# A change to a kernel

A Trainium2 kernel in Tile. Each change is traced through the code before it is run; then its result is given, and at the end why.

## The inputs

The reference program's inputs, by name, type and shape:

~~~text
x: float32 [64, 128, 160]
ctx_2048: float32 [64, 77, 256]
fside_S_0: float32 [128]
L0_xattn_to_q_w: float32 [160, 160]
L0_xattn_to_k_w: float32 [256, 160]
L0_xattn_to_v_w: float32 [256, 160]
L0_xattn_to_k_object_w: float32 [256, 160]
L0_xattn_to_v_object_w: float32 [256, 160]
L0_xattn_to_k_others_w: float32 [256, 160]
L0_xattn_to_v_others_w: float32 [256, 160]
L0_xattn_to_k_ip_w: float32 [256, 160]
L0_xattn_to_v_ip_w: float32 [256, 160]
L0_xattn_to_out_w: float32 [160, 160]
L0_xattn_to_out_b: float32 [160]
L1_xattn_Wq: float32 [160, 160]
L1_xattn_Wk: float32 [256, 160]
L1_xattn_Wv: float32 [256, 160]
L1_xattn_Wk_ip: float32 [256, 160]
L1_xattn_Wv_ip: float32 [256, 160]
L1_xattn_Wout: float32 [160, 160]
L1_xattn_bout: float32 [160]
L2_xattn_Wq: float32 [160, 160]
L2_xattn_Wk: float32 [160, 256]
L2_xattn_Wv: float32 [160, 256]
L2_xattn_Wk_ip: float32 [160, 256]
L2_xattn_Wv_ip: float32 [160, 256]
L2_xattn_Wo: float32 [160, 160]
L2_xattn_bo: float32 [160]
L3_xattn_W_q: float32 [160, 160]
L3_xattn_W_k: float32 [256, 160]
L3_xattn_W_v: float32 [256, 160]
L3_xattn_W_k_ip: float32 [256, 160]
L3_xattn_W_v_ip: float32 [256, 160]
L3_xattn_W_out: float32 [160, 160]
L3_xattn_b_out: float32 [160]
~~~

## The kernel

This version passes the check below. Parts that the changes do not touch are left out, as marked.

~~~python
import math
from contextlib import ExitStack
import numpy as np
import concourse.bass as bass
import concourse.tile as tile
from concourse import mybir
from concourse._compat import with_exitstack
F32 = mybir.dt.float32
F16 = mybir.dt.float16
AF = mybir.ActivationFunctionType
ALU = mybir.AluOpType
AX = mybir.AxisListType
PSUM = bass.MemoryType.PSUM
DRAM = bass.MemoryType.DRAM
H, D, C = 20, 8, 160
S, T, CE = 128, 77, 256
NIP, TT = 4, 73
NG, GH = 7, 3
GW = GH * T
SCALE = 1.0 / math.sqrt(D)
MROW = 96
KST = MROW + H
G = 4
NSTR = 2
OFFSET = 30
PSB = {"A": 2, "B": 2, "M": 2}
ACT_K = ()
NQ = G * S
TOK = G * T
SHUF = [24 + r // D if r < 24 else (r if r < 27 else 24) for r in range(32)]
def nheads(g):
    return min(GH, H - GH * g)
def tile_off(g, i):
    return 0 if i == 0 else nheads(g) * T - 128
def host_consts():
    kmask = np.zeros((72, GH), np.float32)
    for r in range(72):
# ... lines 38 to 68 left out
def xattn_kernel(ctx: ExitStack, tc: tile.TileContext, a: dict, out: bass.AP, layers=(0, 1, 2, 3)):
    nc = tc.nc
    x, ctx_t = a["x"], a["ctx_2048"]
    B = x.shape[0]
    NGRP = B // G
    NBT = min(B, 32)
    NA = B // NBT
    pools = {}
    def pool(name, bufs=1, space=None):
        kw = {"space": space} if space is not None else {}
        return ctx.enter_context(tc.tile_pool(name=name, bufs=bufs, **kw))
    cst = pool("cst")
    dram = pool("dram", 1, DRAM)
    psum = pool("psum", 2, PSUM)
    pvp = pool("pvp", 1, PSUM)
    ring = pool("ring")
    pro = ctx.enter_context(ExitStack())
    w = pro.enter_context(tc.tile_pool(name="wpro", bufs=2))
    def ps(tag, shape, dt=F32, name="m"):
        return psum.tile(shape, dt, name="ps_" + name, tag=tag, bufs=PSB[tag])
    def ct(name, shape, dt=F32):
        return cst.tile(shape, dt, name=name, tag=name)
# ... lines 91 to 105 left out
    kblks, vblks, qss, pvs = [], [], [], []
    for i in range(NSTR):
        kb = ring.tile([128, G, NG, GW], F16, name=f"kb{i}", tag=f"kb{i}")
        for b in range(G):
            (nc.gpsimd if b % 2 else nc.vector).memset(kb[:, b], 0.0)
            nc.sync.dma_start(kb[MROW:KST, b], a["c_kind"])
        kblks.append(kb)
        vb = ring.tile([128, G, NG, 2, 32], F32, name=f"vb{i}", tag=f"vb{i}")
        for b in range(G):
            nc.sync.dma_start(vb[:, b].rearrange("p a b c -> p (a b c)"), a["c_vinit"])
        vblks.append(vb)
        q_ = ring.tile([128, NG, NQ], F16, name=f"qs{i}", tag=f"qs{i}")
        nc.gpsimd.memset(q_, 0.0)
        qss.append(q_)
    for i in range(2):
        p_ = pvp.tile([128, 2, 2, S], F32, name=f"pv{i}", tag=f"pv{i}")
        nc.vector.memset(p_, 1.0)
        pvs.append(p_)
    NP3 = 1
    phis, plos, mvs = [], [], []
    for i in range(NP3):
        ph = ring.tile([128, H, S], F16, name=f"ph{i}", tag=f"ph{i}")
        pl = ring.tile([128, H, S], F16, name=f"pl{i}", tag=f"pl{i}")
        nc.gpsimd.memset(ph, 0.0)
        nc.gpsimd.memset(pl, 0.0)
        phis.append(ph)
        plos.append(pl)
    for i in range(2):
        mh = ring.tile([128, H, 86], F16, name=f"mh{i}", tag=f"mh{i}")
        ml = ring.tile([128, H, 86], F16, name=f"ml{i}", tag=f"ml{i}")
        nc.sync.dma_start(mh.rearrange("p a b -> p (a b)"), a["c_mv1"])
        nc.gpsimd.memset(ml, 0.0)
        mvs.append((mh, ml))
    def load_w(W, transposed):
        kin = W.shape[1] if transposed else W.shape[0]
        nch = (kin + 127) // 128
        dst = w.tile([128, 2, C], F32, name="wld", tag="wld")
        if not transposed:
            for c in range(nch):
                n = min(128, kin - c * 128)
                nc.sync.dma_start(dst[:n, c, :], W[c * 128:c * 128 + n, :])
            return dst
        src = w.tile([128, 2, CE], F32, name="wsrc", tag="wsrc", bufs=1)
        nc.sync.dma_start(src[:, 0, :kin], W[0:128, :])
        nc.sync.dma_start(src[:32, 1, :kin], W[128:160, :])
        for c in range(nch):
            n = min(128, kin - c * 128)
            p_ = ps("M", [128, C])
            nc.tensor.transpose(p_[:n, 0:128], src[:, 0, c * 128:c * 128 + n], ident)
            nc.tensor.transpose(p_[:n, 128:160], src[:32, 1, c * 128:c * 128 + n], ident[:32, :32])
            nc.vector.tensor_copy(dst[:n, c, :], p_[:n])
        return dst
# ... lines 158 to 166 left out
    for t_ in (wqh, wql, wqr):
# ... lines 168 to 177 left out
    bias3 = ct("bias3", [S, C])
    def padq(t_, l, rows):
        return t_[rows, l, 0:6, 0:24], t_[rows, l, 6, 0:16]
    def gsplit(ap):
        return ap[:, 0:144].rearrange("p (g r) -> p g r", r=24), ap[:, 144:160]
    for l in (3, 0, 1, 2):
# ... lines 184 to 193 left out
        for k_, src_ in enumerate((r0, r1)):
# ... lines 195 to 212 left out
        else:
            src = w.tile([128, 2, CE], F32, name="wsrc", tag="wsrc", bufs=1)
# ... lines 215 to 218 left out
                p_ = ps("M", [128, C])
# ... lines 220 to 223 left out
    ipnT = [ct(f"ipnT{i}", [128, 2, NA, 128], F16) for i in range(2)]
    kipd = [dram.tile([C + 8, B, NIP], F16, name=f"kipd{i}", tag=f"kipd{i}") for i in range(2)]
    vipd = dram.tile([NA, NIP, NBT, C], F32, name="vipd", tag="vipd")
    ipT = [w.tile([128, 2, NA, 128], F16, name=f"ipT{i}", bufs=1) for i in range(2)]
    if 3 in layers:
        wkip = load_w(a["L3_xattn_W_k_ip"], False)
        wvip = load_w(a["L3_xattn_W_v_ip"], False)
        wkiph = w.tile([128, 2, C], F16, name="wkiph", bufs=1)
        wkipl = w.tile([128, 2, C], F16, name="wkipl", bufs=1)
        wviph = w.tile([128, 2, C], F16, name="wviph", bufs=1)
        wvipl = w.tile([128, 2, C], F16, name="wvipl", bufs=1)
        for s_, h_, l_ in ((wkip, wkiph, wkipl), (wvip, wviph, wvipl)):
            nc.scalar.copy(h_, s_)
            nc.vector.tensor_tensor(l_, s_, h_, ALU.subtract)
        NT = NIP * NBT
# ... lines 239 to 241 left out
        for ai in range(NA):
            ip = w.tile([128, CE], F32, name="ip", bufs=1)
            for n in range(NIP):
                nc.sync.dma_start(ip[n * NBT:(n + 1) * NBT, :], ctx_t[ai * NBT:(ai + 1) * NBT, TT + n, :])
            sq = w.tile([128, CE], F32, name="ipsq", bufs=1)
            nc.vector.tensor_tensor(sq[:NT], ip[:NT], ip[:NT], ALU.mult)
            ss = w.tile([128, 1], F32, name="ipss", bufs=1)
# ... lines 249 to 253 left out
            rr = w.tile([128, 1], F32, name="iprr", bufs=1)
            nc.vector.reciprocal(rr[:NT], ss[:NT])
            ipn = w.tile([128, CE], F32, name="ipn", bufs=1)
            nc.vector.tensor_scalar(ipn[:NT], ip[:NT], rr[:NT], None, ALU.mult)
            for src_, dst_ in ((ip, ipT), (ipn, ipnT)):
                h_ = w.tile([128, 2, CE], F16, name="iphl", bufs=1)
# ... lines 260 to 262 left out
                    p_ = ps("M", [128, 2, 128], F16)
# ... lines 264 to 266 left out
        for m0, mn in ((0, 128), (128, 32)):
            p_ = ps("M", [128, NA, 128])
# ... lines 269 to 273 left out
            kh = w.tile([128, NA, NBT, NIP], F16, name="kiph", bufs=1)
            kl = w.tile([128, NA, NBT, NIP], F16, name="kipl", bufs=1)
# ... lines 276 to 284 left out
        for ai in range(NA):
            p_ = ps("M", [128, C])
# ... lines 287 to 291 left out
            vv = w.tile([128, C], F32, name="vipsb", bufs=1)
            nc.vector.tensor_copy(vv[:NT], p_[:NT])
            nc.sync.dma_start(vipd[ai].rearrange("n b c -> (n b) c"), vv[:NT])
    pro.close()
    w = pool("w", 2)
    NDR = NSTR + 1
    kds = [[dram.tile([4 * C + 8, TOK], F16, name=f"kd{i}_{k}", tag=f"kd{i}_{k}") for k in range(2)] for i in range(NDR)]
    vds = [dram.tile([TOK, 4 * C], F32, name=f"vd{i}", tag=f"vd{i}") for i in range(NDR)]
    def do_kv(gi):
        kd, vd = kds[gi % NDR], vds[gi % NDR]
        b0 = gi * G
        cf = ctx_t[b0:b0 + G].rearrange("b t f -> (b t) f")
        cx = w.tile([128, 3, CE], F32, name="cx", bufs=1)
        nc.sync.dma_start(cx[:, 0:2, :], cf[0:256].rearrange("(k p) f -> p k f", p=128))
        nc.sync.dma_start(cx[:52, 2, :], cf[256:308])
        ch = w.tile([128, 2, 3, CE], F16, name="ch", bufs=1)
        cT = [w.tile([128, 2, TOK], F16, name=f"cT{i}", bufs=1) for i in range(2)]
# ... lines 309 to 311 left out
        for i in range(2):
            p_ = ps("M", [128, 2, TOK], F16, name="cT")
# ... lines 314 to 316 left out
            nc.vector.tensor_copy(cT[i], p_)
        for m in range(5):
            p_ = ps("M", [128, TOK], name="kp")
            k_ = 0
            for c in range(2):
# ... lines 322 to 324 left out
            kh = w.tile([128, TOK], F16, name="kh")
            kl = w.tile([128, TOK], F16, name="kl")
# ... lines 327 to 330 left out
            if m == 4:
                nc.sync.dma_start(kd[0][640:648, :], kh[0:8])
                nc.sync.dma_start(kd[1][640:648, :], kl[0:8])
        for k_, n in ((0, 128), (1, 128), (2, 52)):
            vs = w.tile([128, 4 * C], F32, name="vs", bufs=1)
            for o0, on in ((0, 480), (480, 160)):
                p_ = ps("M", [128, 480], name="vp")
                i = 0
                for c in range(2):
                    for wt, xt in ((wvh, cT[0]), (wvl, cT[0]), (wvh, cT[1])):
                        nc.tensor.matmul(p_[:n, :on], xt[:, c, k_ * 128:k_ * 128 + n], wt[:, c, o0:o0 + on], start=(i == 0), stop=(i == 5))
                        i += 1
                nc.scalar.copy(vs[:n, o0:o0 + on], p_[:n, :on])
            nc.sync.dma_start(vd[k_ * 128:k_ * 128 + n, :], vs[:n])
        gh = gl = None
        if 3 in layers:
            ai, bb = divmod(b0, NBT)
            p_ = ps("M", [TT, G, T], name="gram")
            for b in range(G):
                for part in range(2):
                    k_ = 0
                    for c in range(2):
                        for i, j in ((0, 0), (0, 1), (1, 0)):
                            lh = cT[i][:, c, b * T:b * T + TT]
                            if part == 0:
                                nc.tensor.matmul(p_[:, b, 0:TT], lh, cT[j][:, c, b * T:b * T + TT], start=(k_ == 0), stop=(k_ == 5))
                            else:
                                rh = ipnT[j][:, c, ai, :NIP * NBT].rearrange("p (n b) -> p n b", b=NBT)[:, :, bb + b]
                                nc.tensor.matmul(p_[:, b, TT:T], lh, rh, start=(k_ == 0), stop=(k_ == 5))
                            k_ += 1
            gh = w.tile([TT, G, T], F16, name="gh", bufs=2)
            gl = w.tile([TT, G, T], F16, name="gl", bufs=2)
            nc.scalar.copy(gh, p_)
            nc.vector.tensor_tensor(gl, p_, gh, ALU.subtract)
        return gh, gl
    cnt = {"pv": 0, "p3": 0, "mv": 0}
    def nxt(name, lst):
        i = cnt[name]
        cnt[name] += 1
        return lst[i % len(lst)]
    def load_kblk(st, gi, l):
        kd, kb = kds[gi % NDR], kblks[st]
        nt = T if l < 3 else TT
        kc = w.tile([72, NG, TOK], F16, name="kc", bufs=1)
        for sl_, i in ((0, 0), (1, 1), (2, 0)):
            nc.sync.dma_start(kc[24 * sl_:24 * sl_ + 24], kd[i][l * C:l * C + 168, :].rearrange("(g r) t -> r g t", r=24))
        if l == 3:
            ki = w.tile([72, NG, G, NIP], F16, name="ki", bufs=1)
            for sl_, i in ((0, 0), (1, 1), (2, 0)):
                nc.sync.dma_start(ki[24 * sl_:24 * sl_ + 24], kipd[i].rearrange("(g r) b n -> r g b n", r=24)[:, :, gi * G:gi * G + G, :])
        kcv = kc.rearrange("p g (b t) -> p b g t", b=G)
        for j in range(GH):
            ng = NG if j < 2 else NG - 1
            dst, src_, m_ = kb[0:72, :, 0:ng, j * T:j * T + nt], kcv[:, :, 0:ng, 0:nt], kmask[0:72, j:j + 1]
            if j in ACT_K:
                nc.scalar.activation(dst, src_, AF.Copy, scale=m_)
            else:
                nc.vector.tensor_scalar(dst, src_, m_, None, ALU.mult)
            if l == 3:
                nc.vector.tensor_scalar(kb[0:72, :, 0:ng, j * T + TT:(j + 1) * T], ki[:, 0:ng].rearrange("p g b n -> p b g n"), m_, None, ALU.mult)
        return kb
    def load_vblk(st, gi, l):
        vd, vb = vds[gi % NDR], vblks[st]
        vdv = vd.rearrange("(b t) c -> t b c", b=G)[:, :, l * C:(l + 1) * C]
        for i in range(2):
            vf = w.tile([128, G, C], F32, name="vf", bufs=2)
            if i == 0:
                nc.sync.dma_start(vf[0:77], vdv[0:77])
                nc.sync.dma_start(vf[77:128], vdv[0:51])
            else:
                nc.sync.dma_start(vf[0:51], vdv[26:77])
                nc.sync.dma_start(vf[51:128], vdv[0:77])
            for b in range(G):
                nc.gpsimd.tensor_tensor(
                    vb[:, b, 0:6, i, 0:24], vf[:, b, 0:144].rearrange("p (g r) -> p g r", r=24),
                    vmask[:, 0:1, i, :].to_broadcast([128, 6, 24]), ALU.mult)
            nc.gpsimd.tensor_tensor(vb[:, :, 6, i, 0:16], vf[:, :, 144:160], vmask[:, 1:2, i, 0:16].to_broadcast([128, G, 16]), ALU.mult)
        return vb
    def do_q(st, xs, l):
        xhl = w.tile([128, G, 352], F16, name="xhl")
        xT = w.tile([128, 3, NQ], F16, name="xT")
        pA_ = ps("M", [128, 2, NQ], F16, name="xTa")
        pB_ = ps("M", [96, NQ], F16, name="xTb")
        for b2 in range(0, G, 2):
            bs = slice(b2, b2 + 2)
            nc.scalar.copy(xhl[:, bs, 0:128], xs[:, bs, 0:128])
            nc.scalar.copy(xhl[:, bs, 256:288], xs[:, bs, 128:160])
            nc.gpsimd.tensor_tensor(xhl[:, bs, 128:256], xs[:, bs, 0:128], xhl[:, bs, 0:128], ALU.subtract)
            nc.gpsimd.tensor_tensor(xhl[:, bs, 288:320], xs[:, bs, 128:160], xhl[:, bs, 256:288], ALU.subtract)
            nc.gpsimd.tensor_copy(xhl[:, bs, 320:352], xhl[:, bs, 256:288])
            for b in range(b2, b2 + 2):
                for i in range(2):
                    nc.tensor.transpose(pA_[:, i, b * S:(b + 1) * S], xhl[:, b, i * 128:(i + 1) * 128], ident16)
                nc.tensor.transpose(pB_[:, b * S:(b + 1) * S], xhl[:, b, 256:352], ident16)
        nc.scalar.copy(xT[:, 0:2], pA_)
        nc.vector.tensor_copy(xT[0:96, 2], pB_)
        yield
        qs = qss[st]
        qhl = w.tile([128, 2, 2, NQ], F16, name="qhl")
        for hf in range(2):
            gs = range(4 * hf, min(NG, 4 * hf + 4))
            n = 32 * len(gs)
            pq = ps("M", [128, NQ], name="q")
            for k_, (wt, rows, sl_) in enumerate(((wqh, 128, 0), (wql, 128, 0), (wqh, 128, 1), (wqr, 96, 2))):
                for g in gs:
                    c0 = 32 * (g % 4)
                    nc.tensor.matmul(pq[c0:c0 + 32, :], wt[:rows, l, g, :], xT[:rows, sl_, :], start=(k_ == 0), stop=(k_ == 3))
            nc.scalar.copy(qhl[:n, 0, hf], pq[:n])
            nc.vector.tensor_tensor(qhl[:n, 1, hf], pq[:n], qhl[:n, 0, hf], ALU.subtract)
        qv = qs.rearrange("p (h g) n -> p g h n", g=4) if NG == 8 else None
        for gb in range(4):
            nh = 2 if gb < 3 else 1
            for slot, t_ in ((0, 0), (1, 0), (2, 1)):
                if nh == 2:
                    nc.sync.dma_start(qs[24 * slot:24 * slot + 24, gb:gb + 5:4, :], qhl[32 * gb:32 * gb + 24, t_, :, :])
                else:
                    nc.sync.dma_start(qs[24 * slot:24 * slot + 24, gb, :], qhl[32 * gb:32 * gb + 24, t_, 0, :])
        yield
    def do_max(qs, kb, l, ipS=None):
        nt = T if l < 3 else TT
        for b2 in range(0, G, 2):
            m16 = w.tile([128, 2, H], F16, name="m16")
            for b in range(b2, b2 + 2):
                for i in range(4):
                    gs = range(2 * i, min(NG, 2 * i + 2))
                    nh = sum(nheads(g) for g in gs)
                    pa = ps("A", [128, 2 * GW], name="A")
                    for k_, g in enumerate(gs):
                        wd = nheads(g) * T
                        nc.tensor.matmul(pa[:, k_ * GW:k_ * GW + wd], qs[0:96, g, b * S:(b + 1) * S], kb[0:96, b, g, 0:wd], start=True, stop=True)
                    v = pa[:, 0:nh * T].rearrange("p (h t) -> p h t", t=T)
                    nc.vector.tensor_reduce(m16[:, b - b2, 6 * i:6 * i + nh], v[:, :, 0:nt], AX.X, ALU.max)
                    if ipS is not None:
                        nc.scalar.copy(ipS[:, b, 6 * i:6 * i + nh, :], v[:, :, TT:T])
                if b % 2 == 0:
                    yield
            pm = ps("M", [H, 2, S], F16, name="mT")
            for k_ in range(2):
                nc.tensor.transpose(pm[:, k_, :], m16[:, k_, :], ident16)
            mT = w.tile([H, 2 * S], F16, name="mT")
            nc.scalar.copy(mT, pm.rearrange("p b s -> p (b s)"))
            nc.sync.dma_start(qs[MROW:KST, :, b2 * S:(b2 + 2) * S], mT[:, None, :].to_broadcast([H, NG, 2 * S]))
            yield
    def do_layer(st, gi, l, xs, xn):
        kb = load_kblk(st, gi, l)
        vb = load_vblk(st, gi, l)
        yield
        yield from do_q(st, xs, l)
        qs = qss[st]
        yield from do_max(qs, kb, l)
        pv = None
        for b in range(G):
            if b % 2 == 0:
                pv = nxt("pv", pvs)
                at = w.tile([128, 2, 2, S], F32, name="at")
            for hf in range(2):
                gs = list(range(4 * hf, min(NG, 4 * hf + 4)))
                for i in range(2):
                    pb = ps("B", [128, 4, S], name="B")
                    for k_, g in enumerate(gs):
                        o = tile_off(g, i)
                        nc.tensor.matmul(pb[:, k_, :], kb[0:KST, b, g, o:o + 128], qs[0:KST, g, b * S:(b + 1) * S], start=True, stop=True)
                    P = w.tile([128, 4, S], F32, name="P", bufs=4)
                    nc.scalar.activation(P[:, 0:len(gs)], pb[:, 0:len(gs)], AF.Exp, scale=SCALE)
                    for k_, g in enumerate(gs):
                        c0 = 32 * (g % 4)
                        nc.tensor.matmul(pv[c0:c0 + 27, b % 2, hf, :], vb[:, b, g, i, 0:27], P[:, k_, :], start=(i == 0), stop=(i == 1))
            yield
            if b % 2 == 1:
                t1 = w.tile([128, 512], F32, name="t1", bufs=2)
                nc.vector.transpose(t1, pv.rearrange("p b h s -> p (b h s)"))
                rd = w.tile([128, 16, 3], F32, name="rd", bufs=2)
                tv = t1.rearrange("p (k r) -> p k r", r=32)
                nc.vector.reciprocal(rd, tv[:, :, 24:27])
                tn_ = tv[:, :, 0:24].rearrange("p k (j d) -> p k j d", d=D)
                nc.gpsimd.tensor_tensor(tn_, tn_, rd[:, :, :, None].to_broadcast([128, 16, 3, D]), ALU.mult)
                nc.vector.tensor_copy(tv[:, :, 24:25], one16)
                nc.vector.transpose(at.rearrange("p b h s -> p (b h s)"), t1)
                po = ps("M", [128, 2, C], name="out")
                for k_ in range(2):
                    nc.tensor.matmul(po[:, k_, :], at[:, k_, 0, :], wo[:, l, 0, :], start=True, stop=False)
                    nc.tensor.matmul(po[:, k_, :], at[0:96, k_, 1, :], wo[0:96, l, 1, :], start=False, stop=True)
                nc.vector.tensor_tensor(xn[:, b - 1:b + 1], po, xs[:, b - 1:b + 1], ALU.add)
                yield
    def do_layer3(st, gi, xs, gh, gl):
        b0 = gi * G
        ai, bb = divmod(b0, NBT)
        kb = load_kblk(st, gi, 3)
        vd = vds[gi % NDR]
        v3 = w.tile([TT, G, C], F32, name="v3", bufs=1)
        nc.sync.dma_start(v3, vd.rearrange("(b t) c -> t b c", b=G)[0:TT, :, 3 * C:4 * C])
        vip = w.tile([80, G, C], F32, name="vip", bufs=1)
        for n in range(NIP):
            srcd = vipd[ai, n, bb:bb + G, :]
            nc.sync.dma_start(vip[n * H:(n + 1) * H], srcd[None].to_broadcast([H, G, C]))
        for b in range(G):
            vv = vip[:, b].rearrange("p (h d) -> p h d", d=D)
            nc.gpsimd.tensor_tensor(vv, vv, vipm[:, :, None].to_broadcast([80, H, D]), ALU.mult)
        ipS = w.tile([128, G, H, NIP], F32, name="ipS", bufs=1)
        yield
        yield from do_q(st, xs, 3)
        qs = qss[st]
        yield from do_max(qs, kb, 3, ipS)
        sm = w.tile([128, G, H, 13], F32, name="sm", bufs=1)
        nsq = w.tile([128, G, H], F32, name="nsq", bufs=1)
        for b in range(G):
            nc.gpsimd.tensor_tensor(xs[:, b], xs[:, b], bias3, ALU.add)
        for b in range(G):
            mh, ml = nxt("mv", mvs)
            nc.vector.tensor_copy(mh[0:TT, :, 0:T], gh[:, b:b + 1, :].to_broadcast([TT, H, T]))
            nc.vector.tensor_copy(ml[0:TT, :, 0:T], gl[:, b:b + 1, :].to_broadcast([TT, H, T]))
            vv = v3[:, b].rearrange("p (h d) -> p h d", d=D)
            nc.gpsimd.tensor_copy(mh[0:TT, :, 77:85], vv)
            nc.gpsimd.tensor_tensor(ml[0:TT, :, 77:85], vv, mh[0:TT, :, 77:85], ALU.subtract)
            ph, pl = phis[cnt["p3"] % NP3], plos[cnt["p3"] % NP3]
            cnt["p3"] += 1
            PA = w.tile([128, H, TT], F32, name="PA", bufs=1)
            for i in range(4):
                gs = range(2 * i, min(NG, 2 * i + 2))
                nh = sum(nheads(g) for g in gs)
                pa = ps("A", [128, 2 * GW], name="A2")
# ... lines 552 to 557 left out
            for i in range(5):
                pb = ps("B", [TT, 4, S], name="B3")
# ... lines 560 to 562 left out
                P = w.tile([TT, 4, S], F32, name="P3", bufs=2)
# ... lines 564 to 568 left out
            for i in range(4):
                pk = ps("A", [128, 5, 86], name="K")
# ... lines 571 to 576 left out
                tmp = w.tile([128, TT], F16, name="tmp", bufs=2)
# ... lines 578 to 580 left out
                nc.scalar.copy(sm[:, b, hsl, :], pk[:, :, TT:86])
            yield
        den = sm[:, :, :, 12]
        nrm = w.tile([128, G, H], F32, name="nrm", bufs=1)
        nc.vector.tensor_scalar(nsq, nsq, 1e-30, None, ALU.max)
        nc.scalar.activation(nrm, nsq, AF.Ln)
        nc.scalar.activation(nrm, nrm, AF.Exp, scale=0.5)
        nc.vector.scalar_tensor_tensor(nrm, den, 1e-12, nrm, ALU.mult, ALU.max)
        r2 = w.tile([128, G, H], F32, name="r2", bufs=1)
        nc.vector.reciprocal(r2, nrm)
        u = w.tile([128, G, NIP, H], F32, name="u", bufs=1)
        mx = w.tile([128, G, H], F32, name="mx", bufs=1)
# ... lines 593 to 598 left out
        sm2 = w.tile([128, G, H], F32, name="sm2", bufs=1)
        for b in range(G):
            nc.vector.tensor_reduce(sm2[:, b], u[:, b].rearrange("p n h -> p h n"), AX.X, ALU.add)
        rs = w.tile([128, G, H], F32, name="rs", bufs=1)
        nc.vector.reciprocal(rs, sm2)
        nc.vector.tensor_scalar(rs, rs, fmask, None, ALU.mult)
        rdn = w.tile([128, G, H], F32, name="rdn", bufs=1)
        nc.vector.reciprocal(rdn, den)
        tn = w.tile([128, G, H, D], F32, name="tn", bufs=1)
        for b in range(G):
# ... lines 609 to 611 left out
        pp = ps("M", [80, G, S], name="pT")
        for b in range(G):
            nc.tensor.transpose(pp[:, b, :], u[:, b].rearrange("p n h -> p (n h)"), ident)
        pT = w.tile([80, G, S], F32, name="pT", tag="P", bufs=4)
        nc.scalar.copy(pT, pp)
        t0 = ps("M", [128, G, S], name="t0")
        t1 = ps("M", [128, S], name="t1")
# ... lines 619 to 625 left out
        for b in range(G):
            nc.tensor.matmul(t1[32 * b:32 * b + 32, :], vip[:, b, 128:160], pT[:, b, :], start=False, stop=True)
        at0 = w.tile([128, G, S], F32, name="at0", tag="at")
        at1 = w.tile([128, S], F32, name="at1", bufs=1)
        nc.scalar.copy(at0, t0)
        nc.vector.tensor_copy(at1, t1)
        yield
        for b2 in range(0, G, 2):
            po = ps("M", [128, 2, C], name="out")
# ... lines 635 to 639 left out
        nc.sync.dma_start(out[gi * G:(gi + 1) * G].rearrange("b s c -> s b c"), xs)
        yield
    def xtile():
        return w.tile([128, G, C], F32, name="xs", tag="xs", bufs=2 * NSTR)
    def prep(gi):
        gg = do_kv(gi)
        xs = xtile()
        nc.sync.dma_start(xs, x[gi * G:(gi + 1) * G].rearrange("b s c -> s b c"))
        return gg, xs
    def stream(st):
        todo = list(range(st, NGRP, NSTR))
        if not todo:
            return
        nxt_ = prep(todo[0])
        yield
        for k_, gi in enumerate(todo):
            (gh, gl), xs = nxt_
            for l in layers:
                if l < 3:
                    xn = xtile()
                    yield from do_layer(st, gi, l, xs, xn)
                    xs = xn
                else:
                    if k_ + 1 < len(todo):
                        nxt_ = prep(todo[k_ + 1])
                        yield
                    yield from do_layer3(st, gi, xs, gh, gl)
            if 3 not in layers:
                nc.sync.dma_start(out[gi * G:(gi + 1) * G].rearrange("b s c -> s b c"), xs)
                if k_ + 1 < len(todo):
                    nxt_ = prep(todo[k_ + 1])
    live = [stream(st) for st in range(NSTR)]
    lag = [OFFSET * st for st in range(NSTR)]
    step = 0
    while any(s_ is not None for s_ in live):
        for st, s_ in enumerate(live):
            if s_ is None or step < lag[st]:
                continue
            try:
                next(s_)
            except StopIteration:
                live[st] = None
        step += 1
_INS = ["x", "ctx_2048", "fside_S_0",
# ... lines 684 to 687 left out
def kernel(**inputs):
# ... lines 689 to 694 left out
    for name, v in feed.items():
        arrays[f"in_{name}"] = v
        args[name] = nc.dram_tensor(f"in_{name}", v.shape, mybir.dt.from_np(v.dtype), kind="ExternalInput").ap()
    o = nc.dram_tensor("out_0", tuple(feed["x"].shape), F32, kind="ExternalOutput").ap()
# ... lines 699 to 703 left out
~~~

## The check

Each version is built for the chip and then run in the instruction-level simulator with its race detector on. The run must end, and the outputs must be finite and agree with the reference within bounds. A version can fail by a data race, a semaphore race, a deadlock, NaN or inf, wrong values, a read of memory that it has not written, or a refusal by the build. The simulator fills memory that was never written with NaN and refuses most reads of bytes that still belong to an earlier tile. Tile gives a tile its slot at its first write; tiles of one tag take their slots in the order in which the code first writes them, while other ready work may be reordered; a deadlock over slots is found when the kernel is built. The race detector takes semaphore waits and drains, with what follows from them, as order. Queue order serves between TensorE's matmuls and transposes, except in the row-tile case below; on another engine it does not order a compute instruction's write after an earlier compute instruction's read, whatever the distance. It also counts as data races, when nothing orders them, two engines on one PSUM bank and 32-partition quadrant, reads included; two matmuls from different row tiles of one tiling mode into one bank and quadrant; and two Pool instructions in which different Q7 cores both read or both write the same 16 partitions, the cores being counted from each operand's start partition. A wait on an engine's compute instruction covers its earlier compute instructions. Most reads of SBUF or PSUM bytes last written under another tensor's name are refused, padding included.

## Change 1, to the kernel above

~~~diff
--- before.py
+++ after.py
@@ -21,13 +21,13 @@
 MROW = 96
 KST = MROW + H
 G = 4
-NSTR = 2
-OFFSET = 30
-PSB = {"A": 2, "B": 2, "M": 2}
-ACT_K = ()
 NQ = G * S
 TOK = G * T
-SHUF = [24 + r // D if r < 24 else (r if r < 27 else 24) for r in range(32)]
+NSTR = (3, 2)
+LAG = (10, 12)
+ACT_K = ()
+PSB1 = {"A": 2, "B": 2, "M": 2}
+PSB2 = {"A": 3, "B": 2, "M": 3}
 def nheads(g):
     return min(GH, H - GH * g)
 def tile_off(g, i):
@@ -79,13 +79,13 @@
         return ctx.enter_context(tc.tile_pool(name=name, bufs=bufs, **kw))
     cst = pool("cst")
     dram = pool("dram", 1, DRAM)
-    psum = pool("psum", 2, PSUM)
-    pvp = pool("pvp", 1, PSUM)
-    ring = pool("ring")
+    pool_ps = ctx.enter_context(ExitStack())
+    psum = pool_ps.enter_context(tc.tile_pool(name="psum0", bufs=2, space=PSUM))
+    psb = {"M": 2}
     pro = ctx.enter_context(ExitStack())
     w = pro.enter_context(tc.tile_pool(name="wpro", bufs=2))
     def ps(tag, shape, dt=F32, name="m"):
-        return psum.tile(shape, dt, name="ps_" + name, tag=tag, bufs=PSB[tag])
+        return psum.tile(shape, dt, name="ps_" + name, tag=tag, bufs=psb[tag])
     def ct(name, shape, dt=F32):
         return cst.tile(shape, dt, name=name, tag=name)
     ident = ct("ident", [128, 128])
@@ -103,39 +103,6 @@
     one16 = ct("one16", [128, 16, 1])
     nc.vector.memset(one16, 1.0)
     nc.scalar.preload_act_table_set("natural_log_exp_and_others")
-    kblks, vblks, qss, pvs = [], [], [], []
-    for i in range(NSTR):
-        kb = ring.tile([128, G, NG, GW], F16, name=f"kb{i}", tag=f"kb{i}")
-        for b in range(G):
-            (nc.gpsimd if b % 2 else nc.vector).memset(kb[:, b], 0.0)
-            nc.sync.dma_start(kb[MROW:KST, b], a["c_kind"])
-        kblks.append(kb)
-        vb = ring.tile([128, G, NG, 2, 32], F32, name=f"vb{i}", tag=f"vb{i}")
-        for b in range(G):
-            nc.sync.dma_start(vb[:, b].rearrange("p a b c -> p (a b c)"), a["c_vinit"])
-        vblks.append(vb)
-        q_ = ring.tile([128, NG, NQ], F16, name=f"qs{i}", tag=f"qs{i}")
-        nc.gpsimd.memset(q_, 0.0)
-        qss.append(q_)
-    for i in range(2):
-        p_ = pvp.tile([128, 2, 2, S], F32, name=f"pv{i}", tag=f"pv{i}")
-        nc.vector.memset(p_, 1.0)
-        pvs.append(p_)
-    NP3 = 1
-    phis, plos, mvs = [], [], []
-    for i in range(NP3):
-        ph = ring.tile([128, H, S], F16, name=f"ph{i}", tag=f"ph{i}")
-        pl = ring.tile([128, H, S], F16, name=f"pl{i}", tag=f"pl{i}")
-        nc.gpsimd.memset(ph, 0.0)
-        nc.gpsimd.memset(pl, 0.0)
-        phis.append(ph)
-        plos.append(pl)
-    for i in range(2):
-        mh = ring.tile([128, H, 86], F16, name=f"mh{i}", tag=f"mh{i}")
-        ml = ring.tile([128, H, 86], F16, name=f"ml{i}", tag=f"ml{i}")
-        nc.sync.dma_start(mh.rearrange("p a b -> p (a b)"), a["c_mv1"])
-        nc.gpsimd.memset(ml, 0.0)
-        mvs.append((mh, ml))
     def load_w(W, transposed):
         kin = W.shape[1] if transposed else W.shape[0]
         nch = (kin + 127) // 128
@@ -293,12 +260,15 @@
             nc.vector.tensor_copy(vv[:NT], p_[:NT])
             nc.sync.dma_start(vipd[ai].rearrange("n b c -> (n b) c"), vv[:NT])
     pro.close()
-    w = pool("w", 2)
-    NDR = NSTR + 1
-    kds = [[dram.tile([4 * C + 8, TOK], F16, name=f"kd{i}_{k}", tag=f"kd{i}_{k}") for k in range(2)] for i in range(NDR)]
-    vds = [dram.tile([TOK, 4 * C], F32, name=f"vd{i}", tag=f"vd{i}") for i in range(NDR)]
+    pool_ps.close()
+    kds = [[dram.tile([4 * C + 8, TOK], F16, name=f"kd{i}_{k}", tag=f"kd{i}_{k}") for k in range(2)] for i in range(NGRP)]
+    vds = [dram.tile([TOK, 4 * C], F32, name=f"vd{i}", tag=f"vd{i}") for i in range(NGRP)]
+    gds = [dram.tile([TT, 2, TOK], F16, name=f"gd{i}", tag=f"gd{i}") for i in range(NGRP)]
+    xds = [dram.tile([S, G, C], F32, name=f"xd{i}", tag=f"xd{i}") for i in range(NGRP)]
+    def xload(t_, src):
+        nc.sync.dma_start(t_, src)
     def do_kv(gi):
-        kd, vd = kds[gi % NDR], vds[gi % NDR]
+        kd, vd = kds[gi], vds[gi]
         b0 = gi * G
         cf = ctx_t[b0:b0 + G].rearrange("b t f -> (b t) f")
         cx = w.tile([128, 3, CE], F32, name="cx", bufs=1)
@@ -314,7 +284,8 @@
             for c in range(2):
                 for k_, n in ((0, 128), (1, 128), (2, 52)):
                     nc.tensor.transpose(p_[:, c, k_ * 128:k_ * 128 + n], ch[:n, i, k_, c * 128:(c + 1) * 128], ident16[:n, :n])
-            nc.vector.tensor_copy(cT[i], p_)
+            nc.scalar.copy(cT[i], p_)
+        yield
         for m in range(5):
             p_ = ps("M", [128, TOK], name="kp")
             k_ = 0
@@ -331,6 +302,7 @@
             if m == 4:
                 nc.sync.dma_start(kd[0][640:648, :], kh[0:8])
                 nc.sync.dma_start(kd[1][640:648, :], kl[0:8])
+            yield
         for k_, n in ((0, 128), (1, 128), (2, 52)):
             vs = w.tile([128, 4 * C], F32, name="vs", bufs=1)
             for o0, on in ((0, 480), (480, 160)):
@@ -342,40 +314,37 @@
                         i += 1
                 nc.scalar.copy(vs[:n, o0:o0 + on], p_[:n, :on])
             nc.sync.dma_start(vd[k_ * 128:k_ * 128 + n, :], vs[:n])
-        gh = gl = None
-        if 3 in layers:
-            ai, bb = divmod(b0, NBT)
-            p_ = ps("M", [TT, G, T], name="gram")
-            for b in range(G):
-                for part in range(2):
-                    k_ = 0
-                    for c in range(2):
-                        for i, j in ((0, 0), (0, 1), (1, 0)):
-                            lh = cT[i][:, c, b * T:b * T + TT]
-                            if part == 0:
-                                nc.tensor.matmul(p_[:, b, 0:TT], lh, cT[j][:, c, b * T:b * T + TT], start=(k_ == 0), stop=(k_ == 5))
-                            else:
-                                rh = ipnT[j][:, c, ai, :NIP * NBT].rearrange("p (n b) -> p n b", b=NBT)[:, :, bb + b]
-                                nc.tensor.matmul(p_[:, b, TT:T], lh, rh, start=(k_ == 0), stop=(k_ == 5))
-                            k_ += 1
-            gh = w.tile([TT, G, T], F16, name="gh", bufs=2)
-            gl = w.tile([TT, G, T], F16, name="gl", bufs=2)
-            nc.scalar.copy(gh, p_)
-            nc.vector.tensor_tensor(gl, p_, gh, ALU.subtract)
-        return gh, gl
-    cnt = {"pv": 0, "p3": 0, "mv": 0}
-    def nxt(name, lst):
-        i = cnt[name]
-        cnt[name] += 1
-        return lst[i % len(lst)]
+            yield
+        ai, bb = divmod(b0, NBT)
+        p_ = ps("M", [TT, G, T], name="gram")
+        for b in range(G):
+            for part in range(2):
+                k_ = 0
+                for c in range(2):
+                    for i, j in ((0, 0), (0, 1), (1, 0)):
+                        lh = cT[i][:, c, b * T:b * T + TT]
+                        if part == 0:
+                            nc.tensor.matmul(p_[:, b, 0:TT], lh, cT[j][:, c, b * T:b * T + TT], start=(k_ == 0), stop=(k_ == 5))
+                        else:
+                            rh = ipnT[j][:, c, ai, :NIP * NBT].rearrange("p (n b) -> p n b", b=NBT)[:, :, bb + b]
+                            nc.tensor.matmul(p_[:, b, TT:T], lh, rh, start=(k_ == 0), stop=(k_ == 5))
+                        k_ += 1
+        gg = w.tile([TT, 2, TOK], F16, name="gg", bufs=1)
+        nc.scalar.copy(gg[:, 0], p_.rearrange("p b t -> p (b t)"))
+        nc.vector.tensor_tensor(gg[:, 1], p_.rearrange("p b t -> p (b t)"), gg[:, 0], ALU.subtract)
+        nc.sync.dma_start(gds[gi], gg)
+    def nxt(lst):
+        t_ = lst.pop(0)
+        lst.append(t_)
+        return t_
     def load_kblk(st, gi, l):
-        kd, kb = kds[gi % NDR], kblks[st]
+        kd, kb = kds[gi], kblks[st]
         nt = T if l < 3 else TT
-        kc = w.tile([72, NG, TOK], F16, name="kc", bufs=1)
+        kc = w.tile([72, NG, TOK], F16, name="kc", tag=f"kc{st % 2}", bufs=1)
         for sl_, i in ((0, 0), (1, 1), (2, 0)):
             nc.sync.dma_start(kc[24 * sl_:24 * sl_ + 24], kd[i][l * C:l * C + 168, :].rearrange("(g r) t -> r g t", r=24))
         if l == 3:
-            ki = w.tile([72, NG, G, NIP], F16, name="ki", bufs=1)
+            ki = w.tile([72, NG, G, NIP], F16, name="ki", tag=f"ki{st}", bufs=1)
             for sl_, i in ((0, 0), (1, 1), (2, 0)):
                 nc.sync.dma_start(ki[24 * sl_:24 * sl_ + 24], kipd[i].rearrange("(g r) b n -> r g b n", r=24)[:, :, gi * G:gi * G + G, :])
         kcv = kc.rearrange("p g (b t) -> p b g t", b=G)
@@ -390,7 +359,7 @@
                 nc.vector.tensor_scalar(kb[0:72, :, 0:ng, j * T + TT:(j + 1) * T], ki[:, 0:ng].rearrange("p g b n -> p b g n"), m_, None, ALU.mult)
         return kb
     def load_vblk(st, gi, l):
-        vd, vb = vds[gi % NDR], vblks[st]
+        vd, vb = vds[gi], vblks[st]
         vdv = vd.rearrange("(b t) c -> t b c", b=G)[:, :, l * C:(l + 1) * C]
         for i in range(2):
             vf = w.tile([128, G, C], F32, name="vf", bufs=2)
@@ -407,8 +376,8 @@
             nc.gpsimd.tensor_tensor(vb[:, :, 6, i, 0:16], vf[:, :, 144:160], vmask[:, 1:2, i, 0:16].to_broadcast([128, G, 16]), ALU.mult)
         return vb
     def do_q(st, xs, l):
-        xhl = w.tile([128, G, 352], F16, name="xhl")
-        xT = w.tile([128, 3, NQ], F16, name="xT")
+        xhl = w.tile([128, G, 352], F16, name="xhl", tag=f"xhl{st}", bufs=1)
+        xT = w.tile([128, 3, NQ], F16, name="xT", tag=f"xT{st}", bufs=1)
         pA_ = ps("M", [128, 2, NQ], F16, name="xTa")
         pB_ = ps("M", [96, NQ], F16, name="xTb")
         for b2 in range(0, G, 2):
@@ -426,7 +395,7 @@
         nc.vector.tensor_copy(xT[0:96, 2], pB_)
         yield
         qs = qss[st]
-        qhl = w.tile([128, 2, 2, NQ], F16, name="qhl")
+        qhl = w.tile([128, 2, 2, NQ], F16, name="qhl", tag=f"qhl{st}", bufs=1)
         for hf in range(2):
             gs = range(4 * hf, min(NG, 4 * hf + 4))
             n = 32 * len(gs)
@@ -437,7 +406,6 @@
                     nc.tensor.matmul(pq[c0:c0 + 32, :], wt[:rows, l, g, :], xT[:rows, sl_, :], start=(k_ == 0), stop=(k_ == 3))
             nc.scalar.copy(qhl[:n, 0, hf], pq[:n])
             nc.vector.tensor_tensor(qhl[:n, 1, hf], pq[:n], qhl[:n, 0, hf], ALU.subtract)
-        qv = qs.rearrange("p (h g) n -> p g h n", g=4) if NG == 8 else None
         for gb in range(4):
             nh = 2 if gb < 3 else 1
             for slot, t_ in ((0, 0), (1, 0), (2, 1)):
@@ -446,10 +414,10 @@
                 else:
                     nc.sync.dma_start(qs[24 * slot:24 * slot + 24, gb, :], qhl[32 * gb:32 * gb + 24, t_, 0, :])
         yield
-    def do_max(qs, kb, l, ipS=None):
+    def do_max(st, qs, kb, l, ipS=None):
         nt = T if l < 3 else TT
         for b2 in range(0, G, 2):
-            m16 = w.tile([128, 2, H], F16, name="m16")
+            m16 = w.tile([128, 2, H], F16, name="m16", tag=f"m16{st}", bufs=2)
             for b in range(b2, b2 + 2):
                 for i in range(4):
                     gs = range(2 * i, min(NG, 2 * i + 2))
@@ -467,7 +435,7 @@
             pm = ps("M", [H, 2, S], F16, name="mT")
             for k_ in range(2):
                 nc.tensor.transpose(pm[:, k_, :], m16[:, k_, :], ident16)
-            mT = w.tile([H, 2 * S], F16, name="mT")
+            mT = w.tile([H, 2 * S], F16, name="mT", tag=f"mT{st}", bufs=2)
             nc.scalar.copy(mT, pm.rearrange("p b s -> p (b s)"))
             nc.sync.dma_start(qs[MROW:KST, :, b2 * S:(b2 + 2) * S], mT[:, None, :].to_broadcast([H, NG, 2 * S]))
             yield
@@ -477,12 +445,12 @@
         yield
         yield from do_q(st, xs, l)
         qs = qss[st]
-        yield from do_max(qs, kb, l)
+        yield from do_max(st, qs, kb, l)
         pv = None
         for b in range(G):
             if b % 2 == 0:
-                pv = nxt("pv", pvs)
-                at = w.tile([128, 2, 2, S], F32, name="at")
+                pv = nxt(pvs)
+                at = w.tile([128, 2, 2, S], F32, name="at", tag=f"at{st}", bufs=1)
             for hf in range(2):
                 gs = list(range(4 * hf, min(NG, 4 * hf + 4)))
                 for i in range(2):
@@ -490,16 +458,16 @@
                     for k_, g in enumerate(gs):
                         o = tile_off(g, i)
                         nc.tensor.matmul(pb[:, k_, :], kb[0:KST, b, g, o:o + 128], qs[0:KST, g, b * S:(b + 1) * S], start=True, stop=True)
-                    P = w.tile([128, 4, S], F32, name="P", bufs=4)
+                    P = w.tile([128, 4, S], F32, name="P", tag=f"P{st}", bufs=3)
                     nc.scalar.activation(P[:, 0:len(gs)], pb[:, 0:len(gs)], AF.Exp, scale=SCALE)
                     for k_, g in enumerate(gs):
                         c0 = 32 * (g % 4)
                         nc.tensor.matmul(pv[c0:c0 + 27, b % 2, hf, :], vb[:, b, g, i, 0:27], P[:, k_, :], start=(i == 0), stop=(i == 1))
             yield
             if b % 2 == 1:
-                t1 = w.tile([128, 512], F32, name="t1", bufs=2)
+                t1 = w.tile([128, 512], F32, name="t1", tag=f"t1{st}", bufs=1)
                 nc.vector.transpose(t1, pv.rearrange("p b h s -> p (b h s)"))
-                rd = w.tile([128, 16, 3], F32, name="rd", bufs=2)
+                rd = w.tile([128, 16, 3], F32, name="rd", tag=f"rd{st}", bufs=2)
                 tv = t1.rearrange("p (k r) -> p k r", r=32)
                 nc.vector.reciprocal(rd, tv[:, :, 24:27])
                 tn_ = tv[:, :, 0:24].rearrange("p k (j d) -> p k j d", d=D)
@@ -512,39 +480,41 @@
                     nc.tensor.matmul(po[:, k_, :], at[0:96, k_, 1, :], wo[0:96, l, 1, :], start=False, stop=True)
                 nc.vector.tensor_tensor(xn[:, b - 1:b + 1], po, xs[:, b - 1:b + 1], ALU.add)
                 yield
-    def do_layer3(st, gi, xs, gh, gl):
+    def do_layer3(st, gi, xs):
         b0 = gi * G
         ai, bb = divmod(b0, NBT)
         kb = load_kblk(st, gi, 3)
-        vd = vds[gi % NDR]
-        v3 = w.tile([TT, G, C], F32, name="v3", bufs=1)
+        vd = vds[gi]
+        v3 = w.tile([TT, G, C], F32, name="v3", tag=f"v3{st}", bufs=1)
         nc.sync.dma_start(v3, vd.rearrange("(b t) c -> t b c", b=G)[0:TT, :, 3 * C:4 * C])
-        vip = w.tile([80, G, C], F32, name="vip", bufs=1)
+        vip = w.tile([80, G, C], F32, name="vip", tag=f"vip{st}", bufs=1)
+        gg = w.tile([TT, 2, TOK], F16, name="gg", tag=f"gg{st}", bufs=1)
+        nc.sync.dma_start(gg, gds[gi])
+        gh, gl = (gg[:, i].rearrange("p (b t) -> p b t", b=G) for i in range(2))
         for n in range(NIP):
             srcd = vipd[ai, n, bb:bb + G, :]
             nc.sync.dma_start(vip[n * H:(n + 1) * H], srcd[None].to_broadcast([H, G, C]))
         for b in range(G):
             vv = vip[:, b].rearrange("p (h d) -> p h d", d=D)
             nc.gpsimd.tensor_tensor(vv, vv, vipm[:, :, None].to_broadcast([80, H, D]), ALU.mult)
-        ipS = w.tile([128, G, H, NIP], F32, name="ipS", bufs=1)
+        ipS = w.tile([128, G, H, NIP], F32, name="ipS", tag=f"ipS{st}", bufs=1)
         yield
         yield from do_q(st, xs, 3)
         qs = qss[st]
-        yield from do_max(qs, kb, 3, ipS)
-        sm = w.tile([128, G, H, 13], F32, name="sm", bufs=1)
-        nsq = w.tile([128, G, H], F32, name="nsq", bufs=1)
+        yield from do_max(st, qs, kb, 3, ipS)
+        sm = w.tile([128, G, H, 13], F32, name="sm", tag=f"sm{st}", bufs=1)
+        nsq = w.tile([128, G, H], F32, name="nsq", tag=f"nsq{st}", bufs=1)
         for b in range(G):
             nc.gpsimd.tensor_tensor(xs[:, b], xs[:, b], bias3, ALU.add)
         for b in range(G):
-            mh, ml = nxt("mv", mvs)
+            mh, ml = nxt(mvs)
             nc.vector.tensor_copy(mh[0:TT, :, 0:T], gh[:, b:b + 1, :].to_broadcast([TT, H, T]))
             nc.vector.tensor_copy(ml[0:TT, :, 0:T], gl[:, b:b + 1, :].to_broadcast([TT, H, T]))
             vv = v3[:, b].rearrange("p (h d) -> p h d", d=D)
             nc.gpsimd.tensor_copy(mh[0:TT, :, 77:85], vv)
             nc.gpsimd.tensor_tensor(ml[0:TT, :, 77:85], vv, mh[0:TT, :, 77:85], ALU.subtract)
-            ph, pl = phis[cnt["p3"] % NP3], plos[cnt["p3"] % NP3]
-            cnt["p3"] += 1
-            PA = w.tile([128, H, TT], F32, name="PA", bufs=1)
+            ph, pl = nxt(phl)
+            PA = w.tile([128, H, TT], F32, name="PA", bufs=2)
             for i in range(4):
                 gs = range(2 * i, min(NG, 2 * i + 2))
                 nh = sum(nheads(g) for g in gs)
@@ -581,30 +551,30 @@
                 nc.scalar.copy(sm[:, b, hsl, :], pk[:, :, TT:86])
             yield
         den = sm[:, :, :, 12]
-        nrm = w.tile([128, G, H], F32, name="nrm", bufs=1)
+        nrm = w.tile([128, G, H], F32, name="nrm", tag=f"nrm{st}", bufs=1)
         nc.vector.tensor_scalar(nsq, nsq, 1e-30, None, ALU.max)
         nc.scalar.activation(nrm, nsq, AF.Ln)
         nc.scalar.activation(nrm, nrm, AF.Exp, scale=0.5)
         nc.vector.scalar_tensor_tensor(nrm, den, 1e-12, nrm, ALU.mult, ALU.max)
-        r2 = w.tile([128, G, H], F32, name="r2", bufs=1)
+        r2 = w.tile([128, G, H], F32, name="r2", tag=f"r2{st}", bufs=1)
         nc.vector.reciprocal(r2, nrm)
-        u = w.tile([128, G, NIP, H], F32, name="u", bufs=1)
-        mx = w.tile([128, G, H], F32, name="mx", bufs=1)
+        u = w.tile([128, G, NIP, H], F32, name="u", tag=f"u{st}", bufs=1)
+        mx = w.tile([128, G, H], F32, name="mx", tag=f"mx{st}", bufs=1)
         for b in range(G):
             nc.vector.tensor_tensor(u[:, b].rearrange("p n h -> p h n"), sm[:, b, :, 0:4], r2[:, b, :, None].to_broadcast([128, H, NIP]), ALU.mult)
             nc.vector.scalar_tensor_tensor(u[:, b].rearrange("p n h -> p h n"), ipS[:, b], 2.0 * SCALE, u[:, b].rearrange("p n h -> p h n"), ALU.mult, ALU.add)
             nc.vector.tensor_reduce(mx[:, b], u[:, b].rearrange("p n h -> p h n"), AX.X, ALU.max)
             nc.vector.tensor_tensor(u[:, b], u[:, b], mx[:, b:b + 1, :].to_broadcast([128, NIP, H]), ALU.subtract)
         nc.scalar.activation(u, u, AF.Exp, scale=0.5)
-        sm2 = w.tile([128, G, H], F32, name="sm2", bufs=1)
+        sm2 = w.tile([128, G, H], F32, name="sm2", tag=f"sm2{st}", bufs=1)
         for b in range(G):
             nc.vector.tensor_reduce(sm2[:, b], u[:, b].rearrange("p n h -> p h n"), AX.X, ALU.add)
-        rs = w.tile([128, G, H], F32, name="rs", bufs=1)
+        rs = w.tile([128, G, H], F32, name="rs", tag=f"rs{st}", bufs=1)
         nc.vector.reciprocal(rs, sm2)
         nc.vector.tensor_scalar(rs, rs, fmask, None, ALU.mult)
-        rdn = w.tile([128, G, H], F32, name="rdn", bufs=1)
+        rdn = w.tile([128, G, H], F32, name="rdn", tag=f"rdn{st}", bufs=1)
         nc.vector.reciprocal(rdn, den)
-        tn = w.tile([128, G, H, D], F32, name="tn", bufs=1)
+        tn = w.tile([128, G, H, D], F32, name="tn", tag=f"tn{st}", bufs=1)
         for b in range(G):
             nc.vector.tensor_tensor(u[:, b], u[:, b], rs[:, b:b + 1, :].to_broadcast([128, NIP, H]), ALU.mult)
             nc.vector.tensor_tensor(tn[:, b], sm[:, b, :, 4:12], rdn[:, b, :, None].to_broadcast([128, H, D]), ALU.mult)
@@ -612,7 +582,7 @@
         pp = ps("M", [80, G, S], name="pT")
         for b in range(G):
             nc.tensor.transpose(pp[:, b, :], u[:, b].rearrange("p n h -> p (n h)"), ident)
-        pT = w.tile([80, G, S], F32, name="pT", tag="P", bufs=4)
+        pT = w.tile([80, G, S], F32, name="pT", tag=f"pT{st}", bufs=1)
         nc.scalar.copy(pT, pp)
         t0 = ps("M", [128, G, S], name="t0")
         t1 = ps("M", [128, S], name="t1")
@@ -625,8 +595,8 @@
             nc.tensor.matmul(t1[32 * b:32 * b + 32, :], tb[:, 128:160], ident, start=True, stop=False)
         for b in range(G):
             nc.tensor.matmul(t1[32 * b:32 * b + 32, :], vip[:, b, 128:160], pT[:, b, :], start=False, stop=True)
-        at0 = w.tile([128, G, S], F32, name="at0", tag="at")
-        at1 = w.tile([128, S], F32, name="at1", bufs=1)
+        at0 = w.tile([128, G, S], F32, name="at0", tag=f"at0{st}", bufs=1)
+        at1 = w.tile([128, S], F32, name="at1", tag=f"at1{st}", bufs=1)
         nc.scalar.copy(at0, t0)
         nc.vector.tensor_copy(at1, t1)
         yield
@@ -639,47 +609,83 @@
             nc.vector.tensor_tensor(xs[:, b2:b2 + 2], po, xs[:, b2:b2 + 2], ALU.add)
         nc.sync.dma_start(out[gi * G:(gi + 1) * G].rearrange("b s c -> s b c"), xs)
         yield
-    def xtile():
-        return w.tile([128, G, C], F32, name="xs", tag="xs", bufs=2 * NSTR)
-    def prep(gi):
-        gg = do_kv(gi)
-        xs = xtile()
-        nc.sync.dma_start(xs, x[gi * G:(gi + 1) * G].rearrange("b s c -> s b c"))
-        return gg, xs
-    def stream(st):
-        todo = list(range(st, NGRP, NSTR))
-        if not todo:
-            return
-        nxt_ = prep(todo[0])
-        yield
-        for k_, gi in enumerate(todo):
-            (gh, gl), xs = nxt_
-            for l in layers:
-                if l < 3:
-                    xn = xtile()
-                    yield from do_layer(st, gi, l, xs, xn)
-                    xs = xn
+    def run(gens, lag):
+        live = list(gens)
+        step = 0
+        while any(s_ is not None for s_ in live):
+            for st, s_ in enumerate(live):
+                if s_ is None or step < lag * st:
+                    continue
+                try:
+                    next(s_)
+                except StopIteration:
+                    live[st] = None
+            step += 1
+    def const_tiles(n, with_v):
+        for i in range(n):
+            kb = w.tile([128, G, NG, GW], F16, name=f"kb{i}", bufs=1)
+            for b in range(G):
+                (nc.gpsimd if b % 2 else nc.vector).memset(kb[:, b], 0.0)
+                nc.sync.dma_start(kb[MROW:KST, b], a["c_kind"])
+            kblks.append(kb)
+            q_ = w.tile([128, NG, NQ], F16, name=f"qs{i}", bufs=1)
+            nc.gpsimd.memset(q_, 0.0)
+            qss.append(q_)
+            if with_v:
+                vb = w.tile([128, G, NG, 2, 32], F32, name=f"vb{i}", bufs=1)
+                for b in range(G):
+                    nc.sync.dma_start(vb[:, b].rearrange("p a b c -> p (a b c)"), a["c_vinit"])
+                vblks.append(vb)
+    kblks, vblks, qss, pvs = [], [], [], []
+    with ExitStack() as p1:
+        w = p1.enter_context(tc.tile_pool(name="w1", bufs=2))
+        psum = p1.enter_context(tc.tile_pool(name="psum1", bufs=2, space=PSUM))
+        psb = PSB1
+        NS = min(NSTR[0], NGRP)
+        const_tiles(NS, True)
+        for i in range(2):
+            p_ = psum.tile([128, 2, 2, S], F32, name=f"pv{i}", bufs=1)
+            nc.vector.memset(p_, 1.0)
+            pvs.append(p_)
+        def stream1(st):
+            for gi in range(st, NGRP, NS):
+                yield from do_kv(gi)
+                xs = w.tile([128, G, C], F32, name="xs", tag=f"xs{st}", bufs=2)
+                nc.sync.dma_start(xs, x[gi * G:(gi + 1) * G].rearrange("b s c -> s b c"))
+                for l in layers:
+                    if l < 3:
+                        xn = w.tile([128, G, C], F32, name="xs", tag=f"xs{st}", bufs=2)
+                        yield from do_layer(st, gi, l, xs, xn)
+                        xs = xn
+                if 3 in layers:
+                    nc.sync.dma_start(xds[gi], xs)
                 else:
-                    if k_ + 1 < len(todo):
-                        nxt_ = prep(todo[k_ + 1])
-                        yield
-                    yield from do_layer3(st, gi, xs, gh, gl)
-            if 3 not in layers:
-                nc.sync.dma_start(out[gi * G:(gi + 1) * G].rearrange("b s c -> s b c"), xs)
-                if k_ + 1 < len(todo):
-                    nxt_ = prep(todo[k_ + 1])
-    live = [stream(st) for st in range(NSTR)]
-    lag = [OFFSET * st for st in range(NSTR)]
-    step = 0
-    while any(s_ is not None for s_ in live):
-        for st, s_ in enumerate(live):
-            if s_ is None or step < lag[st]:
-                continue
-            try:
-                next(s_)
-            except StopIteration:
-                live[st] = None
-        step += 1
+                    nc.sync.dma_start(out[gi * G:(gi + 1) * G].rearrange("b s c -> s b c"), xs)
+        run([stream1(st) for st in range(NS)], LAG[0])
+    kblks, qss, mvs, phl = [], [], [], []
+    with ExitStack() as p2:
+        w = p2.enter_context(tc.tile_pool(name="w2", bufs=2))
+        psum = p2.enter_context(tc.tile_pool(name="psum2", bufs=2, space=PSUM))
+        psb = PSB2
+        NS2 = min(NSTR[1], NGRP) if 3 in layers else 0
+        const_tiles(NS2, False)
+        for i in range(2):
+            ph = w.tile([128, H, S], F16, name=f"ph{i}", bufs=1)
+            pl = w.tile([128, H, S], F16, name=f"pl{i}", bufs=1)
+            nc.gpsimd.memset(ph, 0.0)
+            nc.gpsimd.memset(pl, 0.0)
+            phl.append((ph, pl))
+            mh = w.tile([128, H, 86], F16, name=f"mh{i}", bufs=1)
+            ml = w.tile([128, H, 86], F16, name=f"ml{i}", bufs=1)
+            nc.sync.dma_start(mh.rearrange("p a b -> p (a b)"), a["c_mv1"])
+            nc.gpsimd.memset(ml, 0.0)
+            mvs.append((mh, ml))
+        def stream2(st):
+            for gi in range(st, NGRP, NS2):
+                xs = w.tile([128, G, C], F32, name="xs", tag=f"xs{st}", bufs=2)
+                nc.sync.dma_start(xs, xds[gi])
+                yield from do_layer3(st, gi, xs)
+        run([stream2(st) for st in range(NS2)], LAG[1])
 _INS = ["x", "ctx_2048", "fside_S_0",
         "L0_xattn_to_q_w", "L0_xattn_to_k_w", "L0_xattn_to_v_w", "L0_xattn_to_out_w", "L0_xattn_to_out_b",
         "L1_xattn_Wq", "L1_xattn_Wk", "L1_xattn_Wv", "L1_xattn_Wout", "L1_xattn_bout",
~~~

### Trace

1. Hunks in order.
 - Constants: `NSTR = (3, 2)`, `LAG`, `PSB1`, `PSB2`; `SHUF` dropped.
 - Setup: `psum0` in `pool_ps`; `pvp` and `ring` removed, with the kb/vb/qs/pv/ph/mh blocks.
 - After `pro.close()`: `pool_ps.close()`; DRAM `kds`, `vds`, `gds`, `xds`, one per group.
 - `do_kv`: cT copy moves to ScalarE, yields are added, and the gram goes to `gg` and then `gds`.
 - `load_kblk`, `do_q`, `do_max`, `do_layer`: tags per stream; `kc{st % 2}`; P three slots per stream.
 - `do_layer3`: `gg` reloaded, tags per stream, `phl`, two PA slots.
 - Tail: `run`, `const_tiles`, phase 1 (`w1`, `psum1`), phase 2 (`w2`, `psum2`).

2. Names and closures. `w`, `psum`, `psb`, `kblks`, `qss`, `mvs`, `phl` are locals of `xattn_kernel`, rebound before each `run`; helpers read them at call time. Persistent tiles now carry `name=f"kb{i}"` without a tag. Could they share one slot? `cT{i}`, with `bufs=1` and two live tiles in the passing code, shows that the given name separates them.

3. PSUM. `psum0` holds M 2. `psum1` holds A 2, B 2, M 2 and pv0, pv1: 8 banks of 2 KiB. A pv is 2·2·128·4 = 2048 B, one bank. `psum2` holds A 3, B 2, M 3: 8. The Trainium skill's PSUM page gives 8 banks, so both fit exactly. The ScalarE copy of `cT` and the split of the gram are legal PSUM reads.

4. Yields in `do_kv`: can two streams hold `cT` (one slot, untagged by stream) together? There are 1 + 5 + 3 = 9 yields, so calls 0 to 9 cover the tile's life. A layer has 1 + 2 + 4 + 6 = 13 yields, and a group 9 + 39 = 48. Stream 0 holds cT in steps 0-9 and 48-57, stream 1 in 10-19 and 58-67, stream 2 in 20-29 and 68-77. They never overlap: `LAG` of 10 matches the ten calls exactly.

5. pv is a persistent pair shared by three streams; could a third stream overwrite one in use? A hold lasts three calls. Stream 0 holds from 16, 19, 29, 32, 42, 45; stream 1 from 26, 29, 39, 42, 52, 55; stream 2 from 36, 39, 49, 52, 62, 65. In code order the picks alternate: 16 pv0, 19 pv1, 26 pv0, 29 pv1 (s0), 29 pv0 (s1, whose earlier hold ended at 28), 32 pv1, 36 pv0, 39 pv1, 39 pv0, 42 pv1, 42 pv0, 45 pv1. Later come 62 pv0 (s2), 64 pv1 (s0's next group), 65 pv0, 67 pv1, 74 pv0. Each pick finds its tile's previous hold ended. The 18 picks of a cycle are even, so the pattern repeats.

6. xs slots, two per stream: the load takes one and layer 0's xn the other; layer 1's xn reuses the load's slot, last read in layer 0. `nc.sync.dma_start(xds[gi], xs)` follows the last xn, and phase 2 reads `xds[gi]` through the same DRAM tile, a dependency Tile tracks. `gds[gi]` likewise; `gg` is written whole, both halves, before its DMA.

7. Never-written bytes. `const_tiles` zeroes all of kb and qs, then loads `c_kind` into rows 96-103; phase 2 makes new ones. `nc.vector.memset(p_, 1.0)` covers pv's rows 27-31. ph, pl and ml are zeroed and mh is loaded. `kd` rows up to 648 are written with `m == 4`, and `load_kblk` for l = 3 reads 480 to 648.

8. Phase 1 SBUF: does a third stream fit? Bytes per partition, padded to 32. kb 4·7·231·2 = 12936, padded 12960, times 3 = 38880. vb 7168·3 = 21504. qs 7168·3 = 21504. Subtotal 81888.

9. Rest of `w1`:
 - `do_kv`: cx 3072, ch 3072, cT 2·1248, kh and kl 4·640, vs 2560, gg 1248: 15008.
 - kc 2·4320 = 8640; vf 2·2560 = 5120.
 - xhl 3·2816 = 8448; xT 3·3072 = 9216; qhl 3·4096 = 12288.
 - m16 6·96 = 576; mT 6·512 = 3072.
 - at 3·2048 = 6144; P 9·2048 = 18432; t1 6144; rd 6·192 = 1152.
 - xs 6·2560 = 15360.
 This sums to 109600. With step 8: 191488.

10. `cst` stays open. Its declarations are partly left out, but uses fix most shapes. wqh, wql, wqr: `wt[:rows, l, g, :]` gives 4·7·32·2 = 1792, times 3 = 5376. wvh and wvl: 2·640·2 = 2560 each, from `wt[:, c, o0:o0 + on]`; the K pair supplies the same 640 columns over five blocks, so the four take about 10240. wo is F32 beside F32 `at`, about 4·2·160·4 = 5120 if it holds four layers. ident 512, ident16 256, bias3 640, ipnT 2·512 per `ai`, vmask 384, one16 64, small masks about 96. The total is about 23712.

11. 191488 + 23712 = 215200. The Trainium skill's SBUF page gives 224 KiB less a 16 KiB descriptor scratch, about 208 KiB = 212992. The sum is about 2200 over. Does the same count contradict the passing version? Its ring is about 78500, `w` about 102000 and `cst` 23700: about 204000, which fits. So the count agrees with that version, and the third stream's tiles cross the line. Left-out declarations (K and output weights) and the left-out setup of `kernel` could move the figure by a little.

12. Phase 2 space: kb, qs, ph/pl, mh/ml about 74600; about 39000 per stream for two streams; kc, PA and P3 about 24400; `cst` 23700. That is near 201000 and fits.

13. Weighing. Rotation, yields, banks and DRAM hand-offs close. The one open finding is phase 1's pool, over by about 1 %, met at build on every schedule before anything runs. The forecast is a build refusal for space, with doubt from the unseen constants. Should it fit, the riskiest access is the shared pv pair, closed by `lst.append(t_)` together with the lag of 10.

Verdict before the run: the build refuses it (chance of passing: 33 in 100).

### Result

The version was refused by the build.

~~~text
ValueError: Not enough space for pool "w1" with 187 kb per partition, max_allocated=0 in MemoryType.SB. There was 181.75 kb per partition left
  Pool allocated at kernel.py:641
  line 706, in kernel: xattn_kernel(tc, args, o)
~~~

## Trying a fix

Step 11 found it: pool "w1" needs 187 kb, which is its 191488 bytes; only 181.75 kb is left. The shortfall is 5376 bytes. A repair must free that in `w1` while keeping three streams; one `P` slot per stream is 6144.

~~~diff
--- before.py
+++ after.py
@@ -459,5 +459,5 @@
                         o = tile_off(g, i)
                         nc.tensor.matmul(pb[:, k_, :], kb[0:KST, b, g, o:o + 128], qs[0:KST, g, b * S:(b + 1) * S], start=True, stop=True)
-                    P = w.tile([128, 4, S], F32, name="P", tag=f"P{st}", bufs=3)
+                    P = w.tile([128, 4, S], F32, name="P", tag=f"P{st}", bufs=2)
                     nc.scalar.activation(P[:, 0:len(gs)], pb[:, 0:len(gs)], AF.Exp, scale=SCALE)
                     for k_, g in enumerate(gs):
~~~

`w1` falls to 185344 bytes, 181 kb, under 181.75 kb. Each `P` is written by one activation and last read by the matmuls just below, before any yield, so two slots wait only on earlier code and cannot deadlock. By count `w2` needs about 177400 bytes and likely fits. The new phases have never run, so a hidden race or slot fault remains the main doubt. Chance of passing: 75 in 100.

The patched version passed the check.

The run confirms that `w1` fits with two `P` slots per stream, and that `w2` fits, which the forecast called likely. It shows no hidden race or slot fault in this check; the patched version was not run on a chip. The patch cures the fault for the check. It gives up the third `P` slot, six in all instead of nine, while three streams and both `kc` tags stay. The try's "must free that in `w1`" is too strict: room freed in `cst` would count as well, since the pool gets what is left.

## Why change 1 failed

The deciding rule comes from the message: a pool must fit in the SBUF per partition that is left when it is allocated, and `cst` is still open then. The Trainium skill's SBUF page gives the usable total of about 208 KiB.

Before the change two streams shared one pool's tags: `P` had four slots in all, and most working tiles did not multiply with the streams.

On a chip. The build refuses this version, so no program exists and nothing reaches a chip.

The trace in hindsight. Steps 8 to 11 decided it; the `w1` count in steps 8 and 9 matches the message to the byte.

Step 11 is false in two linked figures, the total of 215200 and "The sum is about 2200 over". The shortfall is 5376 bytes. The gap of about 3170 lies outside `w1`, most of it in `cst`: step 10 put the total of `cst` at "about 23712", while about 212,800 less the 186112 left gives about 26,700. That step rested partly on left-out declarations and said so. Step 13's "about 1 %" inherits the figure; 5376 of 212992 is about 2.5 %.

Step 7 is false in one detail: `KST = MROW + H` with `H` at 20 puts `c_kind` in rows 96-115, not 96-103. The memset covers every row, so the finding of that step stands. Step 2's "rebound before each `run`" does not hold for `mvs` and `phl`, which are bound once, before the second `run`; only phase 2 uses them.

The result settles the doubt whether unseen constants could bring the total under the limit. The rotation, yield and `pv` counts recompute as written, and the patched version's pass agrees with them. It also supports step 12: phase 2 fits with both `kc` slots, which the patch leaves alone. Step 11's "about 204000" for the first version and step 12's "near 201000" also use the low `cst`; with about 26,700 each is about 3,000 higher, and both still fit.

To carry over. When a change adds a stream and gives working tiles a tag per stream, add up the whole pool with padding and every `bufs` count, and set it beside the pools that are still open in the usable SBUF.
